# A change to a kernel

A Trainium2 kernel in raw Bass for eight cores. Each change is traced through the code before it is run; then its result is given, and at the end why.

## The inputs

From the reference program:

~~~python
kernel_name = 'mk_rec_standalone_d1_rec_r8_22a765'
~~~

The reference program's inputs, by name, type and shape, before any split over the cores:

~~~text
r_numeric_feats: float32 [1024, 13]
r_user_input: int32 [1024]
r_item_input: int32 [1024]
r_categorical_feats: int32 [1024, 26]
L0_rec_user_emb: float32 [12500, 64]
L0_rec_item_emb: float32 [12500, 64]
L0_rec_cat_tables: float32 [26, 1250, 64]
L0_rec_num_W: float32 [13, 64]
L0_rec_num_b: float32 [13, 64]
L0_rec_Wc: float32 [4, 2624, 2624]
L0_rec_bc: float32 [4, 2624]
L0_rec_W0: float32 [2624, 1024]
L0_rec_b0: float32 [1024]
L0_rec_Wh: float32 [3, 1024, 1024]
L0_rec_bh: float32 [3, 1024]
L0_rec_Wf: float32 [3648, 1]
L0_rec_bf: float32 [1]
~~~

## The kernel

This version passes the check below. Parts that the changes do not touch are left out, as marked.

~~~python
import concourse.bass as bass
from concourse import mybir
from contextlib import ExitStack
P = 128
CORES = 8
BATCH = 1024
EMB, N_NUM, N_CAT, VOCAB, N_ROWS = 64, 13, 26, 1250, 12500
D = (2 + N_NUM + N_CAT) * EMB
MLP = 1024
NF = N_CAT + 2
FULL = D // P
# ... lines 12 to 18 stand in the diff
BANK = 512
BLOCK = 32
# ... lines 21 to 27 stand in the diff
X0_GROUPS = [(0, 4), (4, 8), (8, 12), (12, 14)]
X_GROUPS = [(4 * q, 4 * q + 4) for q in range(5)] + [(20, 21)]
# ... lines 30 to 45 stand in the diff
        c0, c1 = self.spans[t]
        return self.at[c1] - self.at[c0]
    def pieces(self, t):
        n, w = len(self.tiles[t]), self.width(t)
        if n > 1 and t in self.cuts:
            return [(j * w, (j + 1) * w) for j in range(n)]
        if t in self.cuts:
# ... lines 53 to 60 stand in the diff
ALL_ROWS, H_ROWS = list(range(0, D, P)), list(range(0, MLP, P))
NUM_ORDER = singles(NUM_ROWS[:5]) + [[(NUM_ROWS[6], 6)], [(NUM_ROWS[5], 5)]]
X_ORDER = singles(ALL_ROWS[:19]) + [[(ALL_ROWS[20], 20)], [(ALL_ROWS[19], 19)]]
UP = singles(LOOKED_UP)
# ... lines 65 to 72 stand in the diff
    Phase("N0", ("wc", 0), "num", CROSS, 0, NUM_ORDER, half=5, cuts={6: TWOS}),
    Phase("L0", ("wc", 0), "x0", CROSS, 0, UP, cuts={13: TWOS}),
    Phase("Ma", ("w0", 0), "x0", [BANK], DENSE_BANK, UP_FIVES),
    Phase("Mb", ("w0", 0), "x0", [BANK], DENSE_BANK, UP_FIVES, col0=BANK),
    Phase("L1", ("wc", 1), "x1", CROSS, 0, X_ORDER, half=19, cuts={20: TWOS}),
    Phase("H0a", ("wh", 0), "h0", [BANK], DENSE_BANK, H_FOURS),
    Phase("H0b", ("wh", 0), "h0", [BANK], DENSE_BANK, H_FOURS, col0=BANK),
# ... lines 80 to 93 stand in the diff
        if (_name, _t) in INSIDE:
            TILES += [(PH[INSIDE[(_name, _t)]], _k) for _k in range(PH[INSIDE[(_name, _t)]].n_tiles)]
# ... lines 96 to 104 stand in the diff
    BIAS_ROW0[_name] = _row
    _row += _n
N_BIAS_ROWS = _row
L1_AT, L2_AT, H_AT = 0, 32, 64
N_HB = 8
HB = {"H0a": 0, "H0b": 1, "H1a": 2, "H1b": 3, "H2a": 4, "H2b": 5, "wf": 6}
# ... lines 111 to 147 stand in the diff
def groups_of(kind):
    return X0_GROUPS if kind in ("x0", "y") else H_GROUPS if kind[0] == "h" else X_GROUPS
def group_holding(kind, pos):
# ... lines 151 to 155 left out
def chunk_done(name, c):
    for i, (ph, t) in enumerate(TILES):
        if ph.name == name and ph.closes(t) and ph.spans[t][0] <= c < ph.spans[t][1]:
            return PE_BEFORE[i] + c - ph.spans[t][0] + 1
def build(nc, stream, table, small_in, fold, out):
    f32, f32r, i32 = mybir.dt.float32, mybir.dt.float32r, mybir.dt.int32
    ALU, ACT = mybir.AluOpType, mybir.ActivationFunctionType
    bias_dram = nc.dram_tensor("bias_parts", (2, N_BIAS_ROWS * P), f32, kind="Internal").ap()
    n_up = len(LOOKED_UP)
    with ExitStack() as ctx:
        def sb(name, shape, dt=f32):
            return ctx.enter_context(nc.sbuf_tensor(name, shape, dt))
        def sem(name):
            return ctx.enter_context(nc.semaphore(name))
        raw = sb("raw", [P, RAW, SLOT])
        w_lo = nc.alloc_sbuf_tensor_at("w_lo", [P, RAW, SLOT], f32r, offset=nc.sbuf_base - RAW * SLOT * 4)
# ... lines 172 to 178 stand in the diff
        small = sb("small", [P, SMALL_COLS])
# ... lines 180 to 187 stand in the diff
        y_tmp = wfh[:, 0:BANK]
        wfc, ident = part_of("wfc"), part_of("ident")
        num_fold, feat = h[0:N_NUM + 1, 0:N_NUM * EMB], h[0:N_NUM + 1, N_NUM * EMB:N_NUM * EMB + P]
        bias, bias_hi, bias_lo = part_of("bias"), sb("bias_hi", [P, P], f32r), sb("bias_lo", [P, P], f32r)
        rows = sb("rows", [P, BANK], f32r)
# ... lines 193 to 199 stand in the diff
        s_f_hi, s_f, s_f_scaled = sem("s_f_hi"), sem("s_f"), sem("s_f_scaled")
        s_v_hi, s_v = sem("s_v_hi"), sem("s_v")
        s_bias_split, s_bias_out = sem("s_bias_split"), sem("s_bias_out")
        s_fw_bias, s_l3_bias, s_rows = sem("s_fw_bias"), sem("s_l3_bias"), sem("s_rows")
        s_sel, s_one = sem("s_sel"), sem("s_one")
        s_spread, s_wfh = sem("s_spread"), sem("s_wfh")
        s_num_mm, s_num = sem("s_num_mm"), sem("s_num")
        s_gather = [sem(f"s_gather{q}") for q in range(len(N_GATHERS))]
        s_raw = [sem(f"s_raw{r}") for r in range(RAW)]
        s_load = {(i, n): sem(f"s_load{i}_{n}") for i in IN_LOADS
                  for n in range(len(TILES[i][0].transfers(TILES[i][1])))}
        s_hi, s_lo, s_pe = sem("s_hi"), sem("s_lo"), sem("s_pe")
        kinds = ("x0", "x1", "h0", "x2", "h1", "h2")
# ... lines 213 to 219 stand in the diff
        s_chain = sem("s_chain")
        block = ctx.enter_context(nc.Block())
        def slot(buf, i, a, b, where=slice(0, P)):
            return buf[where, i % buf.shape[1], a:b]
        def loaded(i, piece):
            if i in IN_LOADS:
                return s_load[(i, piece)], 16
            return s_raw[i % RAW], 16 * len([j for j in range(i % RAW, i + 1, RAW) if j not in IN_LOADS])
# ... lines 228 to 230 left out
        def _(sp):
            sp.dma_start(small[:], small_in).then_inc(s_small, 16)
            for i, (ph, t) in enumerate(TILES):
                if i == SP_BIAS_OUT:
                    sp.wait_ge(s_bias_split, 2)
# ... lines 236 to 238 left out
                if i == SP_FW_BIAS:
                    sp.wait_ge(s_bias_out, 32)
                    for name, fw, n in (("M", fw_dense, MLP), ("L0", fw_cross, D)):
                        r0 = BIAS_ROW0[name] * P
                        sp.dma_start(fw[FW_ROWS:P, 0:n].bitcast(f32), bias_dram[:, r0:r0 + n]).then_inc(s_fw_bias, 16)
                if i == SP_ROWS:
                    for name, p0, n, w in (("L1", L1_AT, N_CROSS, XB), ("L2", L2_AT, N_CROSS, XB), ("H", H_AT, N_HB, BANK)):
                        r0 = BIAS_ROW0[name] * P
                        for part_no in range(2):
                            sp.dma_start(rows[p0 + part_no * n:p0 + (part_no + 1) * n, 0:w].bitcast(f32),
                                         bias_dram[part_no, r0:r0 + n * w].rearrange("(c k) -> c k", k=w)
                                         ).then_inc(s_rows, 16)
# ... lines 251 to 259 stand in the diff
            sp.wait_ge(s_res, 1)
            sp.dma_start(out.rearrange("p c -> c p"), res[:]).then_inc(s_stored, 16)
            sp.wait_ge(s_stored, 16)
        @block.gpsimd
        def _(pool):
            pool.wait_ge(s_idx_ok, 1)
            def gather(q, j, at):
                nc.gpsimd.indirect_dma_start(
                    out=x0[:, at:at + EMB], out_offset=None, in_=table,
                    in_offset=bass.IndirectOffsetOnAxis(ap=idx_ok[:, j:j + 1], axis=0)).then_inc(s_gather[q], 16)
# ... lines 270 to 273 left out
            pool.wait_ge(s_relu, RELU_NO["Mb"])
            for q, (a, b) in enumerate(X0_GROUPS):
                if q > 0:
                    pool.wait_ge(s_rest["y"], q)
                heads, rests = (s["x0"][:, a:b, :].rearrange("p t c -> p (t c)") for s in (st_hi, st_lo))
                nc.gpsimd.tensor_tensor(y_tmp[:, 0:(b - a) * P], heads, rests, ALU.add).then_inc(s_y_sum, 1)
# ... lines 280 to 283 left out
        def _(act):
# ... lines 285 to 288 left out
            def split_heads(kind, q):
# ... lines 290 to 296 left out
                    ins.then_inc(s_y, 1)
                    act.wait_ge(s_y, q + 1)
                else:
# ... lines 300 to 305 stand in the diff
            act.wait_ge(s_small, 16)
            f_heads()
            for i, (ph, t) in enumerate(TILES):
                at = (ph.name, t)
                if at == BIAS_HEADS:
                    nc.scalar.copy(bias_hi[0:N_BIAS_ROWS], bias[0:N_BIAS_ROWS]).then_inc(s_bias_split, 1)
                if at == V_SPLIT:
                    nc.scalar.copy(v[:], v_raw).then_inc(s_v_hi, 1)
                if at == NUM_OUT:
                    act.wait_ge(s_num_mm, 2)
                    nc.scalar.copy(x0[:, NUM0:NUM0 + 416], ps[:, DENSE_BANK, 0:416]).then_inc(s_num, 1)
                if at in FW_HEADS:
                    for c in range(PH[FW_HEADS[at]].n_chunks):
# ... lines 319 to 324 stand in the diff
                    act.wait_ge(s_pe, chunk_done(name, 0))
                    nc.scalar.activation(h[:, col0:col0 + BANK], ps[:, DENSE_BANK, :], ACT.Relu).then_inc(s_relu, 1)
                for kind, q in SPLITS.get(at, []):
                    split_heads(kind, q)
                if at == SCALE_F:
                    act.wait_ge(s_f_scaled, 1)
                    f_heads()
                if at in SPREAD_OUT:
                    c = SPREAD_OUT[at]
# ... lines 334 to 346 stand in the diff
        def _(dve):
            n_chain = [0]
            def link(ins):
# ... lines 350 to 352 left out
            def f_rests(times):
                dve.wait_ge(s_f_hi, times)
                nc.vector.tensor_tensor(f_blocks[:, :, 1, :], f_raw, f_blocks[:, :, 0, :], ALU.subtract
                                        ).then_inc(s_f, 1)
            def split_rests(kind, q):
                a, b = groups_of(kind)[q]
                z = ps[:, TURN_BANK, 0:(b - a) * P] if kind != "y" else y_tmp[:, 0:(b - a) * P]
                heads, rests = (s[stationary(kind)][:, a:b, :].rearrange("p t c -> p (t c)") for s in (st_hi, st_lo))
                dve.wait_ge(s_head[kind], q + 1)
                nc.vector.tensor_tensor(rests, z, heads, ALU.subtract).then_inc(s_rest[kind], 1)
            def x_read_out(layer, c):
                a, b = PH[layer].at[c], PH[layer].at[c + 1]
                z = ps[:, c, 0:b - a]
                dve.wait_ge(s_pe, chunk_done(layer, c))
                if layer == "L0":
                    dve.wait_ge(s_num, 2)
                if c == N_CROSS - 1 and layer != "L2":
# ... lines 370 to 391 stand in the diff
            n, wrap, at_row = (idx_f[:, k] for k in range(3))
            link(nc.vector.tensor_copy(n, idx))
            link(nc.vector.scalar_tensor_tensor(wrap, n, 0.0, size, ALU.is_lt, ALU.mult))
# ... lines 395 to 398 left out
            for i, (ph, t) in enumerate(TILES):
                at = (ph.name, t)
                if at == BIAS_RESTS:
# ... lines 402 to 404 left out
                    nc.vector.tensor_copy(sel[:], marks.unsqueeze(2).to_broadcast([P, N_HB, P])).then_inc(s_sel, 1)
                if at == V_SPLIT:
                    dve.wait_ge(s_v_hi, 1)
                    v_rest = v[3 * BLOCK:FW_ROWS]
                    nc.vector.tensor_tensor(v_rest, v_raw[3 * BLOCK:FW_ROWS], v_rest, ALU.subtract).then_inc(s_v, 1)
                if at == NUM_OUT:
                    dve.wait_ge(s_num_mm, 2)
                    nc.vector.tensor_copy(x0[:, NUM0 + 416:CAT0], ps[:, TURN_BANK, 0:416]).then_inc(s_num, 1)
                if at in FW_RESTS:
                    for c in range(PH[FW_RESTS[at]].n_chunks):
                        z, kept = fw_chunk(FW_RESTS[at], c)
                        block2 = slice(2 * BLOCK, 3 * BLOCK)
                        dve.wait_ge(s_fw_hi, FW_NO[FW_RESTS[at]] + c + 1)
                        nc.vector.tensor_tensor(kept[block2], z[block2], kept[block2], ALU.subtract).then_inc(s_fw, 1)
                if at in X_OUT:
                    for c in range(N_CROSS):
                        x_read_out(X_OUT[at], c)
                for kind, q in SPLITS.get(at, []):
# ... lines 423 to 443 stand in the diff
                a, b = groups_of(kind)[q]
                before = IN_TURN.index((kind, q)) - 1
                if before < 0:
                    pe.wait_ge(s_num, 2)
                    pe.wait_ge(s_small, 16)
                elif (kind, q) == ("x0", 1):
                    pe.wait_ge(s_fw, FW_NO["NM"] + 2)
                else:
                    pe.wait_ge(s_rest[IN_TURN[before][0]], IN_TURN[before][1] + 1)
                if kind == "x0":
                    pe.wait_ge(s_gather[q], 16 * N_GATHERS[q])
                elif kind[0] == "x":
                    pe.wait_ge(s_x, X_DONE["L0" if kind == "x1" else "L1"] + chunk_reaching(b - 1))
                else:
                    pe.wait_ge(s_relu, 2 * int(kind[1]) + q + 1)
                src = {"x0": x0, "x1": x, "x2": x}.get(kind, h)
                for j, pos in enumerate(range(a, b)):
                    col = LOOKED_UP[pos] if kind == "x0" else pos * P
                    mm = nc.tensor.transpose(ps[:, TURN_BANK, j * P:(j + 1) * P], src[:, col:col + P], ident)
                mm.then_inc(s_turned[kind], 1)
# ... lines 464 to 468 left out
            def operands(ph):
                if ph.source == "num":
                    return f_blocks[:].rearrange("p t b c -> p t (b c)"), None
                return st_hi[stationary(ph.source)], st_lo[stationary(ph.source)]
# ... lines 473 to 479 left out
            def in_second_half(ph, t, c):
                return t == ph.half and c >= ph.n_chunks // 2
            def product(i, c, st, pos, moving, off, start=False, stop=False):
                ph, t = TILES[i]
                a, n = off + ph.at[c], ph.chunks[c]
                where = slice(0, P)
# ... lines 486 to 491 stand in the diff
                ph, t = TILES[i]
                a = off + ph.at[c] - (ph.at[ph.n_chunks // 2] if in_second_half(ph, t, c) else 0)
                return PIECES_BEFORE[i] + 1 + [n for n, (_, b) in enumerate(ph.pieces(t)) if a < b][0]
            def rest_products(i):
                ph, t = TILES[i]
                hi = operands(ph)[0]
                slabs = slabs_of(ph, t)
                for j, (pos, off) in enumerate(slabs):
                    for c in chunks_of(ph, t):
# ... lines 501 to 506 stand in the diff
                    pe.wait_ge(s_fold, 16)
                    for c in range(2):
                        nc.tensor.matmul(ps[:, DENSE_BANK + c, 0:416], feat, num_fold[:, c * 416:(c + 1) * 416],
# ... lines 510 to 512 left out
                if at in SPREAD_PE:
                    c = SPREAD_PE[at]
                    pe.wait_ge(s_relu, RELU_NO["H0b"])
                    if c > 0:
                        pe.wait_ge(s_wfh, c)
# ... lines 518 to 520 left out
                num = ph.source == "num"
                hi, lo = operands(ph)
                heads = w_hi[:, i % HEADS]
                opens = t == 0
                chunks, slabs = chunks_of(ph, t), slabs_of(ph, t)
                first = opens
                if opens and ph.name in ("L1", "L2"):
                    pe.wait_ge(s_sel, 1)
                    pe.wait_ge(s_rows, 96)
                    for c in range(N_CROSS):
                        pe.wait_ge(s_x, X_DONE["L0" if ph.name == "L1" else "L1"] + c + 1)
                        bias_rows(ph, c, L1_AT if ph.name == "L1" else L2_AT, N_CROSS, c, False)
                    first = False
                if opens and ph.source[0] == "h":
                    pe.wait_ge(s_sel, 1)
                    pe.wait_ge(s_rows, 96)
                    if ph.name == "H0a":
                        pe.wait_ge(s_relu, RELU_NO["Mb"])
                    elif ph.name == "H0b":
# ... lines 540 to 547 stand in the diff
                    first = False
                if opens and ph.name == "NM":
                    pe.wait_ge(s_num, 2)
                    pe.wait_ge(s_rest["x0"], 1)
                if opens and ph.name in ("Ma", "Mb"):
                    pe.wait_ge(s_v, 1)
                    pe.wait_ge(s_fw_bias, 32)
                    if ph.name == "Ma":
                        pe.wait_ge(s_fw, FW_NO["NM"] + 2)
                    if ph.name == "Mb":
# ... lines 558 to 577 stand in the diff
                    steps = [(c, j) for c in chunks for j in range(len(slabs))]
                    if ph.spans[t] != (0, ph.n_chunks):
                        steps = [(c, j) for j in range(len(slabs)) for c in chunks]
                    for c, j in steps:
                        pos, off = slabs[j]
                        pe.wait_ge(s_lo, piece_with(i, c, off))
# ... lines 584 to 586 left out
                        mm = product(i, c, hi, pos, w_lo[:, i % RAW], off, stop=(j == len(slabs) - 1))
                        if j == len(slabs) - 1:
                            mm.then_inc(s_pe, 1)
                    continue
                for j, (pos, off) in enumerate(slabs):
                    for c in chunks:
# ... lines 593 to 612 stand in the diff
    import concourse.bacc as bacc
    from concourse.bass_utils import run_bass_kernel_spmd as run
    v = {k.replace("L0_rec_", "").replace("r_", "", 1) if k.startswith("r_") else k.replace("L0_rec_", ""):
         np.asarray(a) for k, a in inputs.items()}
    f4 = np.float32
    wf = v["Wf"][:, 0]
    w3t = np.zeros((1, D, L3_COLS), f4)
    w3t[0, :, :D] = v["Wc"][3].T
    w3t[0, :, D] = v["bc"][3]
    weights = {"wc": v["Wc"], "w0": v["W0"][None], "wh": v["Wh"], "w3t": w3t}
    blocks = []
# ... lines 624 to 630 stand in the diff
            tile[:HALF] = w[row:row + HALF, ph.col0:ph.col0 + split]
            tile[HALF:, :ph.cols - split] = w[row:row + HALF, ph.col0 + split:ph.col0 + ph.cols]
        else:
            tile = np.concatenate([w[row:row + P, ph.col0 + ph.at[c0]:ph.col0 + ph.at[c1]] for row, _ in ph.tiles[t]],
                                  axis=1)
        blocks += [tile[:, a:b].reshape(-1) for a, b in ph.transfers(t)]
    stream = np.concatenate(blocks)
    bias = np.zeros((N_BIAS_ROWS, P), f4)
    def place(name, b, shift=0):
        at = BIAS_ROW0[name] * P + shift
# ... lines 641 to 644 left out
    at = PH["L1"].at
# ... lines 646 to 650 left out
    marks = np.zeros((P, N_HB), f4)
# ... lines 652 to 656 left out
        fold[j, j * EMB:(j + 1) * EMB] = v["num_W"][j]
    fold[N_NUM] = v["num_b"].reshape(-1)
    feats = np.concatenate([v["numeric_feats"].T, np.ones((1, BATCH), f4)])
# ... lines 660 to 675 stand in the diff
    idx_cst = np.ascontiguousarray(np.broadcast_to(np.stack([size, size - 1, base]), (P, 3, NF)))
    table = np.concatenate([v["cat_tables"].reshape(-1, EMB), v["user_emb"], v["item_emb"]])
# ... lines 678 to 680 left out
    fixed = {"idx_c": idx_cst.reshape(P, 3 * NF), "f": f_in, "bias": bias_cols, "ident": np.eye(P, dtype=f4),
             "marks": marks, "wfc": wf_col, "f_wf": f_scale}
    maps = []
# ... lines 684 to 690 stand in the diff
                     "fold": np.concatenate([fold, feats[:, mine]], axis=1)})
    nc = bacc.Bacc("TRN2", target_bir_lowering=False, num_devices=CORES)
# ... lines 693 to 698 left out
~~~

## The check

Each version is built for the chip and then run in the instruction-level simulator with its race detector on. The run must end, and the outputs must be finite and agree with the reference within bounds. A version can fail by a data race, a semaphore race, a deadlock, NaN or inf, wrong values, a read of memory that it has not written, or a refusal by the build. The simulator fills memory that was never written with NaN and refuses most reads of bytes that still belong to an earlier tile. The race detector takes semaphore waits and drains, with what follows from them, as order. Queue order serves between TensorE's matmuls and transposes, except in the row-tile case below; on another engine it does not order a compute instruction's write after an earlier compute instruction's read, whatever the distance. It also counts as data races, when nothing orders them, two engines on one PSUM bank and 32-partition quadrant, reads included; two matmuls from different row tiles of one tiling mode into one bank and quadrant; and two Pool instructions in which different Q7 cores both read or both write the same 16 partitions, the cores being counted from each operand's start partition. A wait on an engine's compute instruction covers its earlier compute instructions. Most reads of SBUF or PSUM bytes last written under another tensor's name are refused, padding included.

## Change 1, to the kernel above

~~~diff
--- before.py
+++ after.py
@@ -12,7 +12,7 @@
 HALF = D - FULL * P
 HT = MLP // P
 NUM0, CAT0 = 2 * EMB, (2 + N_NUM) * EMB
-NUM_TILES = (CAT0 - NUM0 + P - 1) // P
+F_TILES = (CAT0 - NUM0 + P - 1) // P + 1
 L3_COLS = D + 2
 SLOT = 2640
 RAW, HEADS = 7, 4
@@ -21,7 +21,7 @@
 FW_ROWS = P - 2
 DENSE_BANK, TURN_BANK = 6, 7
 CROSS = [438, 438, 436, 438, 438, 436]
-CROSS_L3 = [438, 438, 438, 438, 438, 436]
+CROSS_L3 = [512, 512, 512, 512, 404, 174]
 N_CROSS = 6
 XB = 438
 LOOKED_UP = [0] + list(range(CAT0, D, P))
@@ -30,16 +30,19 @@
 H_GROUPS = [(0, 4), (4, 8)]
 N_GATHERS = [8, 8, 8, 4]
 class Phase:
-    def __init__(self, name, weight, source, chunks, bank0, tiles, col0=0, half=None, spans=(), cuts=None, loads=None):
+    def __init__(self, name, weight, source, chunks, bank0, tiles, col0=0, half=None, spans=(), cuts=None, loads=None, stays_open=False):
         self.name, self.weight, self.source, self.chunks, self.bank0 = name, weight, source, chunks, bank0
         self.cols, self.col0, self.tiles, self.half = sum(chunks), col0, tiles, half
         self.at = [sum(chunks[:c]) for c in range(len(chunks) + 1)]
         self.n_tiles, self.n_chunks = len(tiles), len(chunks)
         self.spans = [(0, len(chunks))] * (len(tiles) - len(spans)) + list(spans)
         self.first_closing = len(tiles) - max(1, len(spans))
-        self.cuts, self.loads = cuts or {}, loads or {}
+        self.cuts, self.loads, self.stays_open = cuts or {}, loads or {}, stays_open
+        self.direct = ()
     def closes(self, t):
-        return t >= self.first_closing
+        return t >= self.first_closing and not self.stays_open
+    def size(self, t):
+        return len(self.tiles[t]) * self.width(t)
     def width(self, t):
         if t == self.half:
             return self.at[self.n_chunks // 2]
@@ -53,8 +56,24 @@
             ends = [self.at[c] for c in self.cuts[t]]
             return list(zip([0] + ends[:-1], ends))
         return [(0, n * w)]
+    def splits(self, t):
+        return [] if t in self.direct else self.pieces(t)
     def transfers(self, t):
-        return self.pieces(t) if t in self.loads else [(0, len(self.tiles[t]) * self.width(t))]
+        return self.pieces(t) if t in self.loads else [(0, self.size(t))]
+class FoldBlock(Phase):
+    def __init__(self, chunk, bank, direct=False, cuts=None):
+        slabs = [(row, pos) for pos, row in enumerate(NUM_ROWS)]
+        super().__init__(f"N3_{chunk}", ("w3t", 0), "num", [CROSS_L3[chunk]], bank, [slabs[:3], slabs[6:] + slabs[3:6]],
+                         col0=sum(CROSS_L3[:chunk]), cuts=cuts)
+        self.chunk, self.half_cols = chunk, (self.cols + 3) // 4 * 2
+        self.direct = (0, 1) if direct else ()
+    def offset(self, t, j):
+        return j * self.cols if t == 0 else 0 if j == 0 else self.half_cols + (j - 1) * self.cols
+    def size(self, t):
+        return self.offset(t, len(self.tiles[t]))
+    def pieces(self, t):
+        ends = [self.offset(t, j) for j in self.cuts.get(t, [len(self.tiles[t])])]
+        return list(zip([0] + ends[:-1], ends))
 def singles(rows, first=0):
     return [[(row, first + k)] for k, row in enumerate(rows)]
 NUM_ROWS = list(range(NUM0, CAT0, P))
@@ -65,8 +84,6 @@
 UP_FIVES = [[s for (s,) in UP[a:b]] for a, b in ((0, 5), (5, 10), (10, 14))]
 H_FOURS = [[s for (s,) in singles(H_ROWS)[a:b]] for a, b in H_GROUPS]
 NUM_PAIRS = [[(NUM_ROWS[k], k), (NUM_ROWS[k + 1], k + 1)] for k in (0, 2, 4)]
-L3_LAST = [s for (s,) in UP[-3:]]
-L3_SPANS = [(0, 2), (2, 4), (4, 5), (5, 6)]
 TWOS = [2, 4, 6]
 PHASES = [
     Phase("NM", ("w0", 0), "num", [BANK, BANK], DENSE_BANK, NUM_PAIRS[:2] + [[(NUM_ROWS[6], 6)], NUM_PAIRS[2]], half=2),
@@ -80,14 +97,14 @@
     Phase("L2", ("wc", 2), "x2", CROSS, 0, X_ORDER, half=19, cuts={20: TWOS}),
     Phase("H1a", ("wh", 1), "h1", [BANK], DENSE_BANK, H_FOURS),
     Phase("H1b", ("wh", 1), "h1", [BANK], DENSE_BANK, H_FOURS, col0=BANK),
-    Phase("N3", ("w3t", 0), "num", CROSS_L3, 0, NUM_ORDER, half=5, cuts={6: TWOS}),
     Phase("H2a", ("wh", 2), "h2", [BANK], DENSE_BANK, H_FOURS),
     Phase("H2b", ("wh", 2), "h2", [BANK], DENSE_BANK, H_FOURS, col0=BANK),
-    Phase("L3", ("w3t", 0), "y", CROSS_L3, 0, UP[:-3] + [L3_LAST] * 4, spans=L3_SPANS,
-          cuts={10: TWOS, 11: 0, 12: 0, 13: 0, 14: 0}, loads={11, 12, 13, 14})]
+    Phase("L3", ("w3t", 0), "y", CROSS_L3, 0, UP, stays_open=True),
+    FoldBlock(0, TURN_BANK), FoldBlock(1, DENSE_BANK), FoldBlock(2, TURN_BANK), FoldBlock(3, 0),
+    FoldBlock(4, DENSE_BANK, cuts={1: [2, 4]}), FoldBlock(5, 1, direct=True)]
 PH = {ph.name: ph for ph in PHASES}
-INSIDE = {("L1", 7): "Mb", ("L2", 7): "H0b", ("N3", 2): "H1b", ("L3", 3): "H2b"}
-ORDER = ["N0", "NM", "L0", "Ma", "L1", "H0a", "L2", "H1a", "N3", "H2a", "L3"]
+INSIDE = {("L1", 7): "Mb", ("L3", 8): "H2a", ("L3", 10): "H2b"}
+ORDER = ["N0", "NM", "L0", "Ma", "L1", "H0a", "H0b", "L2", "H1a", "H1b", "L3"] + [f"N3_{c}" for c in range(N_CROSS)]
 TILES = []
 for _name in ORDER:
     for _t in range(PH[_name].n_tiles):
@@ -96,9 +113,9 @@
         TILES.append((PH[_name], _t))
 PIECES_BEFORE, PE_BEFORE, AT_STREAM = [0], [0], [0]
 for _ph, _t in TILES:
-    PIECES_BEFORE.append(PIECES_BEFORE[-1] + len(_ph.pieces(_t)))
+    PIECES_BEFORE.append(PIECES_BEFORE[-1] + len(_ph.splits(_t)))
     PE_BEFORE.append(PE_BEFORE[-1] + (_ph.spans[_t][1] - _ph.spans[_t][0] if _ph.closes(_t) else 1))
-    AT_STREAM.append(AT_STREAM[-1] + P * len(_ph.tiles[_t]) * _ph.width(_t))
+    AT_STREAM.append(AT_STREAM[-1] + P * _ph.size(_t))
 IN_LOADS = [i for i, (_ph, _t) in enumerate(TILES) if len(_ph.transfers(_t)) > 1]
 BIAS_ROW0, _row = {}, 0
 for _name, _n in (("M", 8), ("L0", 21), ("L3", 21), ("L1", 21), ("L2", 21), ("H", 24), ("wf", 8)):
@@ -111,37 +128,41 @@
 TURNS = {("N0", 6): [("x0", 0)], ("L0", 2): [("x0", 1)], ("L0", 5): [("x0", 2)], ("L0", 8): [("x0", 3)],
          ("Ma", 2): [("x1", 0)], ("L1", 1): [("x1", 1)], ("L1", 3): [("x1", 2)], ("L1", 5): [("x1", 3)],
          ("Mb", 0): [("x1", 4)], ("L1", 8): [("x1", 5)], ("L1", 10): [("h0", 0)], ("L1", 12): [("h0", 1)],
-         ("L2", 0): [("x2", 0)], ("L2", 2): [("x2", 1)], ("L2", 4): [("x2", 2)], ("L2", 6): [("x2", 3)],
-         ("H0b", 0): [("x2", 4)], ("L2", 8): [("x2", 5)], ("L2", 11): [("h1", 0)], ("L2", 13): [("h1", 1)],
-         ("N3", 3): [("h2", 0)], ("N3", 5): [("h2", 1)]}
+         ("H0b", 0): [("x2", 0)], ("L2", 0): [("x2", 1)], ("L2", 2): [("x2", 2)], ("L2", 4): [("x2", 3)],
+         ("L2", 6): [("x2", 4)], ("L2", 8): [("x2", 5)], ("L2", 11): [("h1", 0)], ("L2", 13): [("h1", 1)],
+         ("L3", 3): [("h2", 0)], ("L3", 5): [("h2", 1)]}
 PLACES = [(ph.name, t) for ph, t in TILES]
 def later(at, n):
     return PLACES[PLACES.index(at) + n]
-SPLIT_AFTER = {("N0", 6): 1, ("Ma", 2): 1, ("L1", 1): 1, ("L2", 0): 0, ("L2", 2): 1}
+SPLIT_AFTER = {("N0", 6): 1, ("Ma", 2): 1, ("L1", 1): 1, ("H0b", 0): 1, ("L2", 0): 1}
 SPLITS = {later(at, SPLIT_AFTER.get(at, 2)): groups for at, groups in TURNS.items()}
 SPLITS.update({("L1", 15): [("y", 0)], ("L1", 17): [("y", 1)], ("L1", 19): [("y", 2)], ("L2", 9): [("y", 3)]})
 IN_TURN = [g for ph, t in TILES for g in TURNS.get((ph.name, t), [])]
-X_OUT = {("Ma", 2): "L0", ("L2", 0): "L1", ("N3", 0): "L2"}
+X_OUT = {("Ma", 2): "L0", ("H0a", 1): "L1", ("H1a", 1): "L2"}
 X_DONE = {"L0": 0, "L1": N_CROSS, "L2": 2 * N_CROSS}
-RELU_OUT = {("L1", 1): "Ma", ("L1", 8): "Mb", ("L2", 1): "H0a", ("L2", 8): "H0b", ("H1b", 0): "H1a", ("N3", 3): "H1b"}
+RELU_OUT = {("L1", 1): "Ma", ("L1", 8): "Mb", ("H0b", 1): "H0a", ("L2", 1): "H0b", ("H1b", 1): "H1a", ("L3", 1): "H1b"}
 RELU_NO = {"Ma": 1, "Mb": 2, "H0a": 3, "H0b": 4, "H1a": 5, "H1b": 6}
-BANK_AFTER = {"Mb": 1, "H1b": 5, "H2a": 6}
-LOGIT_OUT = {("L3", 2): [6], ("L3", 6): [7], ("L3", 14): [0, 1]}
-LOGIT_AT_END = [2, 3, 4, 5]
-FW_HEADS = {("NM", 1): "N0", ("L0", 1): "NM", ("H2a", 1): "N3"}
-FW_RESTS = {("NM", 2): "N0", ("L0", 1): "NM", ("H2a", 1): "N3"}
-FW_NO = {"N0": 0, "NM": 6, "N3": 8}
-LATE_RESTS, AFTER_LATE_RESTS = ("H2a", 1), ("L3", 0)
+BANK_AFTER = {"Mb": 1, "H1b": 5}
+FW_ORDER = [0, 1, 2, 3, 5, 4]
+LOGITS = ["H2a", "H2b"] + FW_ORDER
+LOGIT_OUT = {("L3", 10): ["H2a"], ("L3", 12): ["H2b"], ("N3_2", 0): [0], ("N3_3", 0): [1], "end": [2, 3, 5, 4]}
+FW_HEADS = {("NM", 1): "N0", ("L0", 1): "NM"}
+FW_RESTS = {("NM", 2): "N0", ("L0", 1): "NM"}
+FW_NO = {"N0": 0, "NM": 6}
+FW_PLAIN = {("N3_1", 1): [0], ("N3_2", 1): [1], ("N3_3", 1): [2], "end": [3, 5, 4]}
+V_FW = {("N3_1", 1): 0, ("N3_2", 1): 1, ("N3_3", 1): 2}
+LATE_RESTS = ("N3_4", 1)
+V_ROWS = 2 * BLOCK + 1
 NUM_PE, NUM_OUT = ("N0", 1), ("N0", 3)
 BIAS_HEADS, BIAS_RESTS, V_SPLIT = ("N0", 0), ("N0", 0), ("N0", 2)
 SCALE_F = ("L2", 16)
 SPREAD_PE = {("L2", 12): 0, ("L2", 15): 1}
 SPREAD_OUT = {("L2", 14): 0, ("L2", 17): 1}
-ONES_X = ("N3", 1)
-SP_BIAS_OUT, SP_FW_BIAS, SP_ROWS, SP_L3_BIAS = 12, 18, 20, 86
+ONES_X, FW_ZEROS = ("L3", 2), ("L3", 9)
+SP_BIAS_OUT, SP_FW_BIAS, SP_ROWS, SP_L3_BIAS = 12, 18, 20, PLACES.index(("L3", 9))
 SMALL_AT, _col = {}, 0
-for _name, _n in (("idx", NF), ("idx_c", 3 * NF), ("f", NUM_TILES * BLOCK), ("bias", P), ("ident", P), ("v", P),
-                  ("marks", N_HB), ("wfc", len(LOOKED_UP)), ("f_wf", NUM_TILES)):
+for _name, _n in (("idx", NF), ("idx_c", 3 * NF), ("f", F_TILES * BLOCK), ("bias", P), ("ident", P), ("v", P),
+                  ("v_plain", P), ("marks", N_HB), ("wfc", len(LOOKED_UP)), ("f_wf", F_TILES)):
     SMALL_AT[_name] = (_col, _col + _n)
     _col += _n
 SMALL_COLS = _col
@@ -172,7 +193,9 @@
         w_hi = sb("w_hi", [P, HEADS, SLOT], f32r)
         x0, x = sb("x0", [P, D]), sb("x", [P, D + HALF])
         h = sb("h", [P, MLP])
-        st_hi = {"x0": sb("x0T_hi", [P, n_up, P], f32r), "x": sb("xT_hi", [P, FULL + 1, P], f32r),
+        xT_hi = sb("xT_hi", [P, FULL + 1, P], f32r)
+        fw_plain = nc.alloc_sbuf_tensor_at("fw_plain", [P, (FULL + 1) * P], f32, offset=nc.sbuf_base - (FULL + 1) * P * 4)
+        st_hi = {"x0": sb("x0T_hi", [P, n_up, P], f32r), "x": xT_hi,
                  "h": sb("hT_hi", [P, HT, P], f32r)}
         st_lo = {"x0": sb("x0T_lo", [P, n_up, P], f32r), "x": sb("xT_lo", [P, FULL + 1, P], f32r),
                  "h": sb("hT_lo", [P, HT, P], f32r)}
@@ -180,8 +203,8 @@
         def part_of(name):
             return small[:, SMALL_AT[name][0]:SMALL_AT[name][1]]
         f_raw = part_of("f").rearrange("p (t c) -> p t c", c=BLOCK)
-        f_blocks = sb("f_blocks", [P, NUM_TILES, 4, BLOCK], f32r)
-        f_wf, v_raw, v = part_of("f_wf"), part_of("v"), sb("v", [P, P], f32r)
+        f_blocks = sb("f_blocks", [P, F_TILES, 4, BLOCK], f32r)
+        f_wf, v_raw, v_plain, v = part_of("f_wf"), part_of("v"), part_of("v_plain"), sb("v", [P, P], f32r)
         fw_dense = st_hi["h"][:].rearrange("p t c -> p (t c)")
         fw_cross = st_hi["x"][:].rearrange("p t c -> p (t c)")
         wfh = sb("wfh", [P, MLP])
@@ -193,7 +216,7 @@
         marks, sel = part_of("marks"), sb("sel", [P, N_HB, P], f32r)
         idx, idx_ok = part_of("idx").bitcast(i32), sb("idx_ok", [P, NF], i32)
         idx_c, idx_f = part_of("idx_c").rearrange("p (k n) -> p k n", k=3), sb("idx_f", [P, 3, NF])
-        part, res = sb("part", [P, 8]), sb("res", [1, P])
+        part, res = sb("part", [P, len(LOGITS)]), sb("res", [1, P])
         one, warm = sb("one", [1, 1]), sb("warm", [1, 1])
         ps = ctx.enter_context(nc.psum_tensor("ps", [P, 8, BANK], f32))
         s_small, s_fold, s_idx_ok = sem("s_small"), sem("s_fold"), sem("s_idx_ok")
@@ -213,7 +236,8 @@
         s_turned = {k: sem(f"s_turned_{k}") for k in kinds}
         s_head = {k: sem(f"s_head_{k}") for k in kinds + ("y",)}
         s_rest = {k: sem(f"s_rest_{k}") for k in kinds + ("y",)}
-        s_fw_hi, s_fw = sem("s_fw_hi"), sem("s_fw")
+        s_fw_hi, s_fw, s_fw_plain, s_z = sem("s_fw_hi"), sem("s_fw"), sem("s_fw_plain"), sem("s_z")
+        s_direct, s_fw_zeros = sem("s_direct"), sem("s_fw_zeros")
         s_x, s_relu = sem("s_x"), sem("s_relu")
         s_y_sum, s_y = sem("s_y_sum"), sem("s_y")
         s_part, s_logit, s_res, s_stored = sem("s_part"), sem("s_logit"), sem("s_res"), sem("s_stored")
@@ -251,9 +275,10 @@
                 if i >= RAW:
                     sp.wait_ge(s_pe, pe_after(i - RAW))
                 if i == SP_L3_BIAS:
-                    r0 = BIAS_ROW0["L3"] * P
-                    sp.dma_start(fw_cross[FW_ROWS:P, 0:L3_COLS].bitcast(f32), bias_dram[:, r0:r0 + L3_COLS]
-                                 ).then_inc(s_l3_bias, 16)
+                    r0, n = BIAS_ROW0["L3"], BIAS_ROW0["L1"] - BIAS_ROW0["L3"]
+                    sp.dma_start(fw_plain[V_ROWS - 1:V_ROWS].rearrange("o (r c) -> o r c", c=P),
+                                 small_in[r0:r0 + n, SMALL_AT["bias"][0]:SMALL_AT["bias"][1]].rearrange(
+                                     "(o r) c -> o r c", o=1)).then_inc(s_l3_bias, 16)
                 for n, (a, b) in enumerate(ph.transfers(t)):
                     src = stream[AT_STREAM[i] + P * a:AT_STREAM[i] + P * b].rearrange("(p c) -> p c", p=P)
                     sp.dma_start(slot(raw, i, a, b), src).then_inc(loaded(i, n)[0], 16)
@@ -300,6 +325,12 @@
                     z = ps[:, TURN_BANK, 0:(b - a) * P]
                     act.wait_ge(s_turned[kind], q + 1)
                 nc.scalar.copy(st_hi[stationary(kind)][:, a:b, :].rearrange("p t c -> p (t c)"), z).then_inc(s_head[kind], 1)
+            def fw_copy(c):
+                ph = PH[f"N3_{c}"]
+                n = BLOCK if ph.direct else 2 * BLOCK
+                act.wait_ge(*((s_direct, 1) if ph.direct else (s_pe, chunk_done(ph.name, 0))))
+                nc.scalar.copy(fw_plain[0:n, ph.col0:ph.col0 + ph.cols], ps[0:n, ph.bank0, 0:ph.cols]
+                               ).then_inc(s_fw_plain, 1)
             act.dma_start(h[0:N_NUM + 1, 0:N_NUM * EMB + P], fold).then_inc(s_fold, 16)
             act.wait_ge(s_one, 1)
             nc.scalar.activation(warm[:], one[:], ACT.Sigmoid)
@@ -319,6 +350,8 @@
                         z, kept = fw_chunk(FW_HEADS[at], c)
                         act.wait_ge(s_pe, chunk_done(FW_HEADS[at], c))
                         nc.scalar.copy(kept[0:FW_ROWS], z[0:FW_ROWS]).then_inc(s_fw_hi, 1)
+                for c in FW_PLAIN.get(at, []):
+                    fw_copy(c)
                 if at in RELU_OUT:
                     name = RELU_OUT[at]
                     col0 = PH[name].col0
@@ -334,13 +367,14 @@
                     act.wait_ge(s_rest["y"], len(X0_GROUPS))
                     act.wait_ge(s_spread, c + 1)
                     nc.scalar.copy(wfh[:, c * BANK:(c + 1) * BANK], ps[:, DENSE_BANK, :]).then_inc(s_wfh, 1)
-                if i >= HEADS:
+                if i >= HEADS and ph.splits(t):
                     act.wait_ge(s_pe, pe_after(i - HEADS))
-                n_loaded = 0
-                for n, (a, b) in enumerate(ph.pieces(t)):
+                for n, (a, b) in enumerate(ph.splits(t)):
                     if n == 0 or i in IN_LOADS:
                         act.wait_ge(*loaded(i, n))
                     nc.scalar.copy(slot(w_hi, i, a, b), slot(raw, i, a, b)).then_inc(s_hi, 1)
+            for c in FW_PLAIN["end"]:
+                fw_copy(c)
             act.wait_ge(s_logit, 1)
             nc.scalar.activation(res[:], ps[0:1, TURN_BANK, 0:P], ACT.Sigmoid).then_inc(s_res, 1)
         @block.vector
@@ -370,22 +404,24 @@
                     nc.vector.scalar_tensor_tensor(x[:, D:D + HALF], z[:, b - a - HALF:], 1.0, x0[:, D - HALF:D],
                                                    ALU.add, ALU.mult)
                 nc.vector.scalar_tensor_tensor(x[:, a:b], z, 1.0, x0[:, a:b], ALU.add, ALU.mult).then_inc(s_x, 1)
-            def dense_logit(name):
-                ph = PH[name]
-                w = wfh[:, ph.col0:ph.col0 + BANK]
-                k = N_CROSS + ph.col0 // BANK
-                dve.wait_ge(s_wfh, 2)
-                dve.wait_ge(s_pe, chunk_done(name, 0))
-                nc.vector.scalar_tensor_tensor(w, ps[:, DENSE_BANK, :], 0.0, w, ALU.max, ALU.mult,
-                                               accum_out=part[:, k:k + 1]).then_inc(s_part, 1)
-            def cross_logit(c):
-                ph = PH["L3"]
-                a, b = ph.at[c], ph.at[c + 1]
-                if c == 0:
-                    dve.wait_ge(s_x, 3 * N_CROSS)
-                dve.wait_ge(s_pe, chunk_done("L3", c))
-                nc.vector.scalar_tensor_tensor(x[:, a:b], ps[:, c, 0:b - a], 1.0, x[:, a:b],
-                                               ALU.mult, ALU.mult, accum_out=part[:, c:c + 1]).then_inc(s_part, 1)
+            def logit(part_of_row):
+                k = LOGITS.index(part_of_row)
+                total = part[:, k:k + 1]
+                if part_of_row in ("H2a", "H2b"):
+                    ph = PH[part_of_row]
+                    dve.wait_ge(s_wfh, 2)
+                    dve.wait_ge(s_pe, chunk_done(ph.name, 0))
+                    w = wfh[:, ph.col0:ph.col0 + BANK]
+                    nc.vector.scalar_tensor_tensor(w, ps[:, DENSE_BANK, :], 0.0, w, ALU.max, ALU.mult, accum_out=total
+                                                   ).then_inc(s_part, 1)
+                else:
+                    c = part_of_row
+                    a, b = PH["L3"].at[c], PH["L3"].at[c + 1]
+                    if k == 2:
+                        dve.wait_ge(s_x, 3 * N_CROSS)
+                    dve.wait_ge(s_z, FW_ORDER.index(c) + 1)
+                    nc.vector.scalar_tensor_tensor(x[:, a:b], ps[:, c, 0:b - a], 1.0, x[:, a:b], ALU.mult, ALU.mult,
+                                                   accum_out=total).then_inc(s_part, 1)
             nc.vector.memset(one[:], 1.0).then_inc(s_one, 1)
             dve.wait_ge(s_small, 16)
             size, top, base = (idx_c[:, k] for k in range(3))
@@ -423,21 +459,21 @@
                     split_rests(kind, q)
                 if at == SCALE_F:
                     nc.vector.tensor_tensor(f_raw, f_raw, f_wf.unsqueeze(2).to_broadcast(
-                        [P, NUM_TILES, BLOCK]), ALU.mult).then_inc(s_f_scaled, 1)
+                        [P, F_TILES, BLOCK]), ALU.mult).then_inc(s_f_scaled, 1)
                     f_rests(2)
                 if at == ONES_X:
                     nc.vector.memset(x[:, D:L3_COLS], 1.0)
-                for c in LOGIT_OUT.get(at, []):
-                    if c >= N_CROSS:
-                        dense_logit("H2a" if c == N_CROSS else "H2b")
-                    else:
-                        cross_logit(c)
-                for n, (a, b) in enumerate(ph.pieces(t)):
+                if at == FW_ZEROS:
+                    last = PH[f"N3_{N_CROSS - 1}"]
+                    nc.vector.memset(fw_plain[BLOCK:2 * BLOCK, last.col0:last.col0 + last.cols], 0.0).then_inc(s_fw_zeros, 1)
+                for part_of_row in LOGIT_OUT.get(at, []):
+                    logit(part_of_row)
+                for n, (a, b) in enumerate(ph.splits(t)):
                     dve.wait_ge(s_hi, PIECES_BEFORE[i] + n + 1)
                     nc.vector.tensor_tensor(slot(w_lo, i, a, b), slot(raw, i, a, b), slot(w_hi, i, a, b),
                                             ALU.subtract).then_inc(s_lo, 1)
-            for c in LOGIT_AT_END:
-                cross_logit(c)
+            for part_of_row in LOGIT_OUT["end"]:
+                logit(part_of_row)
         @block.tensor
         def _(pe):
             def transposes(kind, q):
@@ -486,6 +522,7 @@
                 if t == ph.half:
                     where = slice(HALF, P) if in_second_half(ph, t, c) else slice(0, HALF)
                     a -= ph.at[ph.n_chunks // 2] if in_second_half(ph, t, c) else 0
+                    pos += 1 if ph.source == "num" and in_second_half(ph, t, c) else 0
                 return nc.tensor.matmul(ps[:, ph.bank0 + c, 0:n], st[where, pos, :], moving[where, a:a + n],
                                         start=start, stop=stop, skip_group_check=ph.name in ("L1", "L2"))
             def piece_with(i, c, off):
@@ -501,6 +538,46 @@
                         pe.wait_ge(s_lo, piece_with(i, c, off))
                         mm = product(i, c, hi, pos, w_lo[:, i % RAW], off, stop=ph.closes(t) and j == len(slabs) - 1)
                 mm.then_inc(s_pe, 1)
+            def fold_products(i, moving, ready, piece0):
+                ph, t = TILES[i]
+                st = operands(ph)[0]
+                z = ps[:, ph.bank0]
+                for j, (_, pos) in enumerate(ph.tiles[t]):
+                    a = ph.offset(t, j)
+                    pe.wait_ge(ready, piece0 + 1 + [n for n, (_, b) in enumerate(ph.pieces(t)) if a < b][0])
+                    if t == 1 and j == 0:
+                        w = ph.half_cols
+                        nc.tensor.matmul(z[:, 0:w], st[:, pos, :], moving[:, a:a + w], start=False, stop=False)
+                        mm = nc.tensor.matmul(z[:, w:ph.cols], st[:, pos + 1, :], moving[:, a:a + ph.cols - w],
+                                              start=False, stop=False)
+                    else:
+                        mm = nc.tensor.matmul(z[:, 0:ph.cols], st[:, pos, :], moving[:, a:a + ph.cols],
+                                              start=(t == 0 and j == 0 and ready is s_hi),
+                                              stop=(t == 1 and j == len(ph.tiles[t]) - 1 and ready is s_lo))
+                return mm
+            def fold_rests(i):
+                fold_products(i, w_lo[:, i % RAW], s_lo, PIECES_BEFORE[i]).then_inc(s_pe, 1)
+            def fold_directly(i):
+                ph, t = TILES[i]
+                z, w = ps[0:BLOCK, ph.bank0], ph.half_cols
+                pe.wait_ge(*loaded(i, 0))
+                for j, (_, pos) in enumerate(ph.tiles[t]):
+                    a = ph.offset(t, j)
+                    if t == 1 and j == 0:
+                        nc.tensor.matmul(z[:, 0:w], f_raw[:, pos, :], raw[:, i % RAW, a:a + w], start=False, stop=False)
+                        nc.tensor.matmul(z[:, w:ph.cols], f_raw[:, pos + 1, :], raw[:, i % RAW, a:a + ph.cols - w],
+                                         start=False, stop=False)
+                    else:
+                        last = t == 1 and j == len(ph.tiles[t]) - 1
+                        mm = nc.tensor.matmul(z[:, 0:ph.cols], f_raw[:, pos, :], raw[:, i % RAW, a:a + ph.cols],
+                                              start=(t == 0 and j == 0), stop=last)
+                        if last:
+                            mm.then_inc(s_direct, 1)
+            def v_fw(c):
+                ph = PH[f"N3_{c}"]
+                pe.wait_ge(s_fw_plain, FW_ORDER.index(c) + 1)
+                nc.tensor.matmul(ps[:, c, 0:ph.cols], v_plain[0:V_ROWS], fw_plain[0:V_ROWS, ph.col0:ph.col0 + ph.cols],
+                                 start=False, stop=True).then_inc(s_z, 1)
             for i, (ph, t) in enumerate(TILES):
                 at = (ph.name, t)
                 if at == NUM_PE:
@@ -540,8 +617,10 @@
                         pe.wait_ge(s_relu, RELU_NO["H0a"])
                     elif ph.name == "H1a":
                         pe.wait_ge(s_wfh, 2)
+                    elif ph.name == "H2a":
+                        pe.wait_ge(s_relu, RELU_NO["H1b"])
                     elif ph.name == "H2b":
-                        pe.wait_ge(s_part, 1)
+                        pe.wait_ge(s_part, LOGITS.index("H2a") + 1)
                     else:
                         pe.wait_ge(s_relu, BANK_AFTER[ph.name])
                     bias_rows(ph, 0, H_AT, N_HB, HB[ph.name], True)
@@ -558,20 +637,37 @@
                         pe.wait_ge(s_relu, BANK_AFTER["Mb"])
                     nc.tensor.matmul(ps[:, DENSE_BANK, :], v[:], fw_dense[:, ph.col0:ph.col0 + BANK], start=True, stop=False)
                     first = False
-                if at == ("L0", ph.n_tiles - 1) or (opens and ph.name == "L3"):
+                if at == ("L0", ph.n_tiles - 1):
                     pe.wait_ge(s_v, 1)
-                    if ph.name == "L0":
-                        pe.wait_ge(s_fw_bias, 32)
+                    pe.wait_ge(s_fw_bias, 32)
+                    for c in range(N_CROSS):
+                        nc.tensor.matmul(ps[:, c, 0:ph.chunks[c]], v[:], fw_cross[:, ph.at[c]:ph.at[c + 1]],
+                                         start=False, stop=False)
+                    first = False
+                if isinstance(ph, FoldBlock):
+                    if opens and ph.bank0 < N_CROSS:
+                        pe.wait_ge(s_part, LOGITS.index(ph.bank0) + 1)
+                    elif opens and ph.chunk == 0:
+                        pe.wait_ge(s_rest["h2"], len(H_GROUPS))
+                    elif opens and ph.chunk == 1:
+                        pe.wait_ge(s_part, LOGITS.index("H2b") + 1)
+                    elif opens:
+                        pe.wait_ge(s_fw_plain, max(k + 1 for k, c in enumerate(FW_ORDER[:ph.chunk])
+                                                   if PH[f"N3_{c}"].bank0 == ph.bank0))
+                    if at in V_FW:
+                        if V_FW[at] == 0:
+                            pe.wait_ge(s_l3_bias, 16)
+                        v_fw(V_FW[at])
+                    if t in ph.direct:
+                        fold_directly(i)
                     else:
-                        pe.wait_ge(s_l3_bias, 16)
-                    for c in range(N_CROSS):
-                        if ph.name == "L3":
-                            pe.wait_ge(s_fw, FW_NO["N3"] + c + 1)
-                        nc.tensor.matmul(ps[:, c, 0:ph.chunks[c]], v[:], fw_cross[:, ph.at[c]:ph.at[c + 1]],
-                                         start=ph.name == "L3", stop=False)
-                    first = False
+                        pe.wait_ge(s_f, 2)
+                        fold_products(i, heads, s_hi, PIECES_BEFORE[i])
+                        if at != LATE_RESTS:
+                            fold_rests(i)
+                    continue
                 if num:
-                    pe.wait_ge(s_f, 2 if ph.name == "N3" else 1)
+                    pe.wait_ge(s_f, 1)
                 else:
                     pe.wait_ge(s_rest[ph.source], max(group_holding(ph.source, pos) for pos, _ in slabs) + 1)
                 if ph.closes(t) and ph.n_chunks > 1:
@@ -593,20 +689,22 @@
                         pe.wait_ge(s_hi, piece_with(i, c, off))
                         if first and j == 0 and ph.name == "L0":
                             pe.wait_ge(s_fw, FW_NO["N0"] + c + 1)
-                        if first and j == 0 and ph.name == "N3":
+                        if first and j == 0 and ph.name == "L3":
                             pe.wait_ge(s_x, X_DONE["L2"] + c + 1)
                         product(i, c, hi, pos, heads, off, start=(first and j == 0))
                     if lo is not None:
                         for c in chunks:
                             product(i, c, lo, pos, heads, off)
-                if at == AFTER_LATE_RESTS:
-                    rest_products(i - 1)
-                if at != LATE_RESTS:
-                    rest_products(i)
-            for k in list(range(N_CROSS, 8)) + list(range(N_CROSS)):
-                pe.wait_ge(s_part, k - N_CROSS + 1 if k >= N_CROSS else k + 3)
-                mm = nc.tensor.matmul(ps[0:1, TURN_BANK, 0:P], part[:, k:k + 1], ident, start=(k == N_CROSS),
-                                      stop=(k == N_CROSS - 1))
+                rest_products(i)
+            pe.wait_ge(s_fw_zeros, 1)
+            v_fw(3)
+            v_fw(5)
+            fold_rests(PLACES.index(LATE_RESTS))
+            v_fw(4)
+            for k in range(len(LOGITS)):
+                pe.wait_ge(s_part, k + 1)
+                mm = nc.tensor.matmul(ps[0:1, TURN_BANK, 0:P], part[:, k:k + 1], ident, start=(k == 0),
+                                      stop=(k == len(LOGITS) - 1))
             mm.then_inc(s_logit, 1)
 def kernel(**inputs):
     import numpy as np
@@ -624,7 +722,13 @@
     for ph, t in TILES:
         w = weights[ph.weight[0]][ph.weight[1]]
         c0, c1 = ph.spans[t]
-        if t == ph.half:
+        if isinstance(ph, FoldBlock) and t == 1:
+            row, n, c0 = ph.tiles[t][0][0], ph.half_cols, ph.col0
+            half = np.zeros((P, n), f4)
+            half[:HALF] = w[row:row + HALF, c0:c0 + n]
+            half[HALF:, :ph.cols - n] = w[row:row + HALF, c0 + n:c0 + ph.cols]
+            tile = np.concatenate([half] + [w[row:row + P, c0:c0 + ph.cols] for row, _ in ph.tiles[t][1:]], axis=1)
+        elif t == ph.half:
             row = ph.tiles[t][0][0]
             split = ph.at[ph.n_chunks // 2]
             tile = np.zeros((P, split), f4)
@@ -660,16 +764,19 @@
     v_in = np.zeros((4, BLOCK, BATCH), f4)
     v_in[:, :N_NUM + 1] = feats
     v_in = v_in.reshape(P, BATCH)
+    v_plain = v_in.copy()
+    v_plain[2 * BLOCK:] = 0
+    v_plain[V_ROWS - 1] = 1
     v_in[FW_ROWS:] = 1
     n_rows = N_NUM * EMB
-    f_in, f_scale = np.zeros((NUM_TILES * P, BLOCK), f4), np.ones(NUM_TILES * P, f4)
+    f_in, f_scale = np.zeros((F_TILES * P, BLOCK), f4), np.ones(F_TILES * P, f4)
     for j in range(N_NUM):
         f_in[j * EMB:(j + 1) * EMB, j] = v["num_W"][j]
     f_in[:n_rows, N_NUM] = v["num_b"].reshape(-1)
     f_scale[:n_rows] = wf[NUM0:CAT0]
-    f_in[n_rows:], f_scale[n_rows:] = f_in[n_rows - HALF:n_rows], f_scale[n_rows - HALF:n_rows]
-    f_in = f_in.reshape(NUM_TILES, P, BLOCK).transpose(1, 0, 2).reshape(P, NUM_TILES * BLOCK)
-    f_scale = f_scale.reshape(NUM_TILES, P).T
+    f_in[n_rows + P:], f_scale[n_rows + P:] = f_in[n_rows - HALF:n_rows], f_scale[n_rows - HALF:n_rows]
+    f_in = f_in.reshape(F_TILES, P, BLOCK).transpose(1, 0, 2).reshape(P, F_TILES * BLOCK)
+    f_scale = f_scale.reshape(F_TILES, P).T
     idx = np.concatenate([v["categorical_feats"], v["user_input"][:, None], v["item_input"][:, None]], axis=1)
     size = np.array([VOCAB] * N_CAT + [N_ROWS] * 2, f4)
     base = np.array([VOCAB * j for j in range(N_CAT)] + [N_CAT * VOCAB, N_CAT * VOCAB + N_ROWS], f4)
@@ -684,7 +791,7 @@
     for core in range(CORES):
         mine = slice(core * P, (core + 1) * P)
         small = np.zeros((P, SMALL_COLS), f4)
-        own = {"idx": np.ascontiguousarray(idx[mine].astype(np.int32)).view(f4), "v": v_in[:, mine]}
+        own = {"idx": np.ascontiguousarray(idx[mine].astype(np.int32)).view(f4), "v": v_in[:, mine], "v_plain": v_plain[:, mine]}
         for name, a in {**fixed, **own}.items():
             small[:, SMALL_AT[name][0]:SMALL_AT[name][1]] = a
         maps.append({"stream": stream, "table": np.ascontiguousarray(table), "small_in": small,
~~~

### Trace

1. The hunks in order.
 - `NUM_TILES` becomes `F_TILES` = 8. `CROSS_L3` becomes 512,512,512,512,404,174 (sum 2626 = `L3_COLS`).
 - `Phase` gains `stays_open`, `direct`, `size`, `splits`. `FoldBlock` is new: two tiles per L3 chunk.
 - N3 becomes N3_0..N3_5 in banks 7,6,7,0,6,1, placed last. L3 stays open; H2a/H2b sit inside it. H0b and H1b leave L2 and N3.
 - Turn, split, read-out, relu and logit tables move.
 - `fw_plain` aliases xT_hi. `v_plain` is added to `small`. New semaphores: s_fw_plain, s_z, s_direct, s_fw_zeros.
 - SP loads the L3 bias as fp32 into row 64. ACT gets `fw_copy`, DVE `logit` and a memset, PE `fold_products`, `fold_directly`, `v_fw`.
 - The host packs half tiles and shifted `f_in`.

2. Tile order. INSIDE is expanded before the append, so: N0 0-6, NM 7-10, L0 11-24, Ma 25-27, L1 with Mb 28-51, H0a 52-53, H0b 54-55, L2 56-76, H1a 77-78, H1b 79-80, L3 0-7 at 81-88, H2a 89-90, L3 8-9 at 91-92, H2b 93-94, L3 10-13 at 95-98, N3_0..N3_5 at 99-110.

3. Half tile. f rows 768..831 fill tile 6, rows 0-63; rows 832..895 are now zero; `f_in[n_rows + P:]` puts the copy at rows 960..1023, tile 7, partitions 64-127. `product` adds 1 to `pos` in the second half, so N0 and NM read tile 7 there. In the fold, both half matmuls use all 128 rows: tile 6 has zeros below, tile 7 zeros above, and the weights hold both halves side by side. Chunk 512: `half_cols` = 515//4*2 = 256; 404 gives 202; 174 gives 88, leaving 86. Padding is zero, and the algebra is exact.

4. Stream sizes. Chunk 0: t=0 is 3*512 = 1536, t=1 is 256+1536 = 1792, both below 2640. The host tile for t=1 concatenates the same widths, and AT_STREAM uses `size`. N3_4 cuts [2,4] give pieces (0,606),(606,1414); slab j=2 starts at 606 and selects piece 1. Consistent.

5. Counting s_pe. L3 tiles never close, so each counts 1, and `rest_products(i)` increments once. Fold tiles count 1 through `fold_rests`. N3_5 counts 2 in PE_BEFORE but `fold_directly` increments only s_direct. Does anyone wait on those counts? They are the last two tiles, and `fw_copy(5)` uses s_direct. N3_4's second rest comes after the loop; `fw_copy(4)` expects exactly that increment. No wait exceeds what is supplied.

6. IN_LOADS is now empty, so every `loaded(i, n)` is s_raw[i % 7]. PE waits on it for tiles 109 and 110; ACT and DVE skip them because `splits` is empty. The raw bytes stay as the DMA wrote them, under the name raw, and reads end at 522 and 610, exactly the sizes. SP's reuse of those slots waits for tiles 102 and 103.

7. fw_plain: who writes it before `v_fw` reads [0:65]? Rows 0-63 come from `fw_copy` (64 rows), except chunk 5: rows 0-31 by ACT and 32-63 by the DVE memset, gated by `pe.wait_ge(s_fw_zeros, 1)`. Row 64 is the DMA: 21 bias rows of 128 = 2688 columns, with small_in rows 29..49; `n` = 50-29 = 21. PE waits s_l3_bias before `v_fw(0)`. The row matches `v_plain[V_ROWS - 1] = 1`, and rows above 64 are not read. All bytes are covered under that name. The host line building bias_cols is left out, but `bias_hi[0:N_BIAS_ROWS]` shows rows on partitions.

8. Aliasing hazard with xT_hi. Its last readers are L2 matmuls, ending at tile 76. The DMA at index 92 follows `pe_after(85)`. The memset at L3 9 follows DVE's L2 read-outs, which wait for the closing rests. `fw_copy` waits on s_pe of tile 100 or later. The DVE reads of the heads preceded PE's s_rest waits. All three writers are ordered. Placement: xT_hi is 10752 bytes and allocated directly before the `sbuf_base` subtraction.

9. Space. Growth is 128+512+512+4+4 bytes. The visible total is about 206,100 of about 212,800 bytes, so it fits.

10. Moved read-outs. L1's x is read at H0a 1 (tile 53), after L1 closes at 51. x2 group 0 turns at tile 54 and waits s_x. ACT's split at 55 overwrites xT_hi while L1 might still read it? It waits s_turned, a PE instruction after all L1 matmuls, which covers them. PE at H0b opening waits relu H0a, done by ACT at tile 55 before its slot wait; that relu needs tile 53 only. H1b likewise: relu H1a at tile 80 needs tile 78, whose w_lo follows the L2 read-outs, which need tile 76. No cycle.

11. H2. The turns for h2 at L3 3 and 5 need relu 5 and 6, given at tiles 80 and 82. H2a (tile 89) waits relu 6. H2b (93) waits s_part 1, produced by DVE at tile 95; DVE reaches it through w_lo of 94, whose head copy waits only tile 90. It closes.

12. Fold chain. N3_0 takes bank 7 after s_rest h2 = 2. N3_1 takes bank 6 after s_part 2 (DVE at 97). `v_fw(0)` at PE 102 needs s_fw_plain 1: ACT at 102 waits tile 100. DVE logit 0 at 103 waits s_z 1. N3_2 (103) needs s_fw_plain 1, so bank 7 is free. N3_3 (105) in bank 0 waits s_part 3. N3_4 (107) waits s_fw_plain 2. N3_5 (109) in bank 1 waits s_part 4: DVE at 105 waits s_z 2, PE 104, ACT 104, tile 102. Each link points backward.

13. Tail. PE: `v_fw(3)` needs copy 4; `v_fw(5)` copy 5, from s_direct at 110; then the late rests; then `v_fw(4)` copy 6. ACT's order 3,5,4 matches FW_ORDER, and DVE's end list 2,3,5,4 matches LOGITS. The sum into bank 7 starts after `v_fw(2)` has waited for the copy out of N3_2. ACT reads banks 0,1,6 while `v_fw` writes banks 3,5,4: no shared bank there; the late rests write bank 6, and `fw_copy(4)` waits on s_pe for them.

14. Accumulation. L3 starts each bank once with per-chunk s_x waits, and `v_fw` continues it with start=False over the same columns. Fold groups start only on the first head of t=0. The Trainium skill's PSUM page says one start clears the whole bank on the quadrants written; no other group is open in that bank then. N3_5 writes 32 partitions of bank 1 after its logit is consumed. K is 65 for `v_fw`, above 64, so a full-height row tile is used. How the group check treats the two sub-range half matmuls is not shown; they lie inside the opened region.

15. ONES_X on x[:, 2624:2626] comes at L3 2, after the last x2 transpose; logit 5 reads it after s_z, which follows later s_lo waits. x itself is covered by s_x 18.

16. Values. Rows 0-31 and 32-63 hold head and rest folds, each multiplied by the same features; the direct chunk uses unsplit f with zeros below. The sum equals the old fold. `f_raw` is scaled before s_f 2, waited in earlier blocks.

17. No fault is found. The riskiest access is `fw_plain` over xT_hi; `s_fw_plain`, `s_fw_zeros` and `s_l3_bias` close its reads and s_pe its writes. What remains is the unseen group check and left-out helpers. A pass is expected.

Verdict before the run: it passes the check (chance of passing: 83 in 100).

### Result

The version passed the check.

## Why change 1 passed

A near version failed with a data race:

~~~text
PsumBankConflict: PSUM bank conflict (core 0): PE WRITE(ps) and the earlier PE WRITE(ps) both use PSUM bank 7, partitions 0-31, and nothing orders them: the earlier instruction is PE instruction #1717 and engine PE is only synchronized with PE instructions through #1674. PSUM collision: two Tensor Engine matmuls from different row tiles (stationary operands at SBUF partitions 0 and 64, tiling mode 64x128) write the same PSUM bank quadrant (partitions 0-127 and 0-127) without ordering. The PE array runs different row tiles of one tiling mode concurrently; on trn2 this is NRT error 1004 (PSUM_COLLISION) at 4 or more fp32 columns per matmul and silently wrong sums at 1-2 columns.
[cut]
~~~

From that version to this one (the hunks that bear on the fault; 4 others are left out):

~~~diff
--- before.py
+++ after.py
@@ -13,5 +13,5 @@
 HT = MLP // P
 NUM0, CAT0 = 2 * EMB, (2 + N_NUM) * EMB
-NUM_TILES = (CAT0 - NUM0 + P - 1) // P
+F_TILES = (CAT0 - NUM0 + P - 1) // P + 1
 L3_COLS = D + 2
 SLOT = 2640
@@ -547,6 +548,6 @@
                     if t == 1 and j == 0:
                         w = ph.half_cols
-                        nc.tensor.matmul(z[:, 0:w], st[0:HALF, pos, :], moving[0:HALF, a:a + w], start=False, stop=False)
-                        mm = nc.tensor.matmul(z[:, w:ph.cols], st[HALF:P, pos, :], moving[HALF:P, a:a + ph.cols - w],
+                        nc.tensor.matmul(z[:, 0:w], st[:, pos, :], moving[:, a:a + w], start=False, stop=False)
+                        mm = nc.tensor.matmul(z[:, w:ph.cols], st[:, pos + 1, :], moving[:, a:a + ph.cols - w],
                                               start=False, stop=False)
                     else:
@@ -564,7 +565,6 @@
                     a = ph.offset(t, j)
                     if t == 1 and j == 0:
-                        nc.tensor.matmul(z[:, 0:w], f_raw[0:HALF, pos, :], raw[0:HALF, i % RAW, a:a + w],
-                                         start=False, stop=False)
-                        nc.tensor.matmul(z[:, w:ph.cols], f_raw[HALF:P, pos, :], raw[HALF:P, i % RAW, a:a + ph.cols - w],
+                        nc.tensor.matmul(z[:, 0:w], f_raw[:, pos, :], raw[:, i % RAW, a:a + w], start=False, stop=False)
+                        nc.tensor.matmul(z[:, w:ph.cols], f_raw[:, pos + 1, :], raw[:, i % RAW, a:a + ph.cols - w],
                                          start=False, stop=False)
                     else:
@@ -770,12 +770,12 @@
     v_in[FW_ROWS:] = 1
     n_rows = N_NUM * EMB
-    f_in, f_scale = np.zeros((NUM_TILES * P, BLOCK), f4), np.ones(NUM_TILES * P, f4)
+    f_in, f_scale = np.zeros((F_TILES * P, BLOCK), f4), np.ones(F_TILES * P, f4)
     for j in range(N_NUM):
         f_in[j * EMB:(j + 1) * EMB, j] = v["num_W"][j]
     f_in[:n_rows, N_NUM] = v["num_b"].reshape(-1)
     f_scale[:n_rows] = wf[NUM0:CAT0]
-    f_in[n_rows:], f_scale[n_rows:] = f_in[n_rows - HALF:n_rows], f_scale[n_rows - HALF:n_rows]
-    f_in = f_in.reshape(NUM_TILES, P, BLOCK).transpose(1, 0, 2).reshape(P, NUM_TILES * BLOCK)
-    f_scale = f_scale.reshape(NUM_TILES, P).T
+    f_in[n_rows + P:], f_scale[n_rows + P:] = f_in[n_rows - HALF:n_rows], f_scale[n_rows - HALF:n_rows]
+    f_in = f_in.reshape(F_TILES, P, BLOCK).transpose(1, 0, 2).reshape(P, F_TILES * BLOCK)
+    f_scale = f_scale.reshape(F_TILES, P).T
     idx = np.concatenate([v["categorical_feats"], v["user_input"][:, None], v["item_input"][:, None]], axis=1)
     size = np.array([VOCAB] * N_CAT + [N_ROWS] * 2, f4)
~~~

The likeliest place to break was the half tile of a fold block, where two matmuls write two column ranges of one PSUM bank. The near version took them from `st[0:HALF, pos, :]` and `st[HALF:P, pos, :]`. Those are row tiles at partitions 0 and 64, and nothing ordered them. The message names bank 7, stationary partitions 0 and 64 and mode 64x128. It gives no source line, so the N3_0 or N3_2 pair in `fold_products` is likely.

The rule is in the message, and the Trainium skill's PSUM page agrees: queue order between TensorE instructions is not enough across row tiles of one tiling mode that write one bank and quadrant, even at disjoint columns.

This version uses `st[:, pos, :]` and `st[:, pos + 1, :]` on all 128 rows, so neither matmul is a separate row tile. Zeros keep the algebra: `f_in[n_rows + P:]` puts the copy at rows 960 to 1023, the upper half of tile 7, and leaves rows 832 to 959 zero. `fold_directly` has the same form.

The older halves in `product` were safe because each half writes other banks: chunks 0 to 2 and 3 to 5 in N0, L1 and L2, banks 6 and 7 in NM.

Behaviour on a chip: not run.

The trace in hindsight. Step 3 decided it with "both half matmuls use all 128 rows", but used this only for the algebra; the row-tile rule appears only in step 14, for `v_fw`.

Step 9 is false in "128+512+512+4+4 bytes": `f` adds 128, `v_plain` 512, `f_blocks` 512 and `f_wf` 4, so 1156; `part` stays 8 wide.

Step 8 is false in "`fw_copy` waits on s_pe of tile 100 or later": chunk 5 waits `s_direct`. That is still a PE instruction after the L2 matmuls, so the order holds.

The pass settles step 14's doubt about the group check and step 7's left-out bias_cols line for the build and simulator.

To carry over. When a contraction is split into partition halves whose matmuls write one PSUM bank and quadrant, check the start partition and height of each stationary operand: halves at 0 and 64 are different row tiles that queue order does not serialize, while zero-padded operands of all 128 rows are not.
